# A change to a kernel

A Trainium2 kernel in Tile for eight cores. Each change is traced through the code before it is run; then its result is given, and at the end why.

## The inputs

From the reference program:

~~~python
kernel_name = 'mk_adj_resnorm_d1_adj_r2_e8f7cf'
~~~

The reference program's inputs, by name, type and shape, before any split over the cores:

~~~text
x: bfloat16 [32, 256, 384]
adj: bfloat16 [32, 256, 256]
L0_gnn_wq: bfloat16 [384, 384]
L0_gnn_bq: bfloat16 [384]
L0_gnn_wk: bfloat16 [384, 384]
L0_gnn_bk: bfloat16 [384]
L0_gnn_wv: bfloat16 [384, 384]
L0_gnn_bv: bfloat16 [384]
L0_gnn_wo: bfloat16 [384, 384]
L0_gnn_bo: bfloat16 [384]
L0_gnn_w1: bfloat16 [384, 1536]
L0_gnn_b1: bfloat16 [1536]
L0_gnn_w2: bfloat16 [1536, 384]
L0_gnn_b2: bfloat16 [384]
L0_gnn_alpha1: bfloat16 [384]
L0_gnn_gamma1: bfloat16 [384]
L0_gnn_alpha2: bfloat16 [384]
L0_gnn_gamma2: bfloat16 [384]
~~~

## The kernel

This version passes the check below.

~~~python
from concourse import mybir
from concourse.libnrt import PhysicalAddress, get_fabric, logical_to_physical_core_id
BF = mybir.dt.bfloat16
F32 = mybir.dt.float32
ACT = mybir.ActivationFunctionType
ALU = mybir.AluOpType
NB, T, D, H, DH, F = 4, 256, 384, 8, 48, 1536
TOK = NB * T
SCALE = DH ** -0.5
ORDERED = {mybir.EngineType.PE, mybir.EngineType.Activation, mybir.EngineType.DVE, mybir.EngineType.Pool}
OUT_WEIGHT = 1500
PRIORITY = ()
LAG = {"PE": dict(PE=65, ACT=197, DVE=197, POOL=200), "ACT": dict(PE=168, ACT=100, DVE=150, POOL=65),
       "DVE": dict(PE=168, ACT=130, DVE=127, POOL=156), "POOL": dict(PE=168, ACT=75, DVE=72, POOL=105)}
BANK = 2048
CAPS = {"s": 4, "mm": 3, "tp": 3}
STOPS = ((0, 1), (2, 3), (4, 5))
SUM_MIN, SUM_MAX, ADJ_MAX = 1e-12, 1e30, 40.0
class Op:
    pass
class Schedule:
    def __init__(self):
        self.ops, self.spec, self.tiles, self.arrival, self.order = [], {}, {}, {}, []
        self.psum, self.bank = None, {}
    def op(self, eng, dur, fn, reads, writes, uses=(), table=None, boost=0):
        o = Op()
        o.eng, o.dur, o.fn, o.reads, o.writes, o.table, o.boost = eng, dur, fn, list(reads), list(writes), table, boost
        o.temps = [k for k in dict.fromkeys([*reads, *writes, *uses])]
        self.ops.append(o)
    def prepare(self):
        ops = self.ops
        writers, users = {}, {}
        for i, o in enumerate(ops):
            o.i = i
            o.temps = [k for k in o.temps if k in self.spec]
            for k in o.temps:
                users.setdefault(k, []).append(i)
            for k in o.writes:
                writers.setdefault(k, []).append(i)
        for o in ops:
            o.pre = {w for k in o.reads for w in writers.get(k, ()) if w != o.i}
            o.ready0 = max([self.arrival.get(k, 0) for k in o.reads] + [0])
        phases = sorted({o.table for o in ops if o.table is not None})
        for a, b in zip(phases, phases[1:]):
            last = {o.i for o in ops if o.table == a}
            feed = {j for i in last for j in ops[i].pre if ops[j].eng == "PE"}
            for o in ops:
                if o.table == b:
                    o.pre |= last
                    for j in list(o.pre):
                        if ops[j].eng == "PE":
                            ops[j].pre |= feed
        self.post = [[] for _ in ops]
        for o in ops:
            for p in o.pre:
                self.post[p].append(o.i)
        rank = [None] * len(ops)
        def longest(i):
            if rank[i] is None:
                rank[i] = ops[i].dur + 100 + ops[i].boost + max([longest(j) for j in self.post[i]] + [0])
            return rank[i]
        for i in range(len(ops)):
            longest(i)
        self.users, self.phases = users, phases
        return rank
    def place(self, rank):
        ops, users, post, spec = self.ops, self.users, self.post, self.spec
        free = {o.eng: 0 for o in ops}
        end = [None] * len(ops)
        ready = [o.ready0 for o in ops]
        held, left, rings = {}, {k: len(u) for k, u in users.items()}, {}
        banks, count = [0] * 8, {k: 0 for k in CAPS}
        waiting = [len(o.pre) for o in ops]
        avail = {i for i in range(len(ops)) if not waiting[i]}
        loaded = self.phases[0]
        stops = {f"mine{n}": g for g in STOPS for n in g}
        done = {}
        self.order = []
        while avail:
            best = {}
            for i in avail:
                o = ops[i]
                t = max(free[o.eng], ready[i])
                need = {}
                for k in o.temps:
                    if k not in held:
                        pool, _, _, tag, bufs = spec[k]
                        if pool is None:
                            if count[tag] + bufs > CAPS[tag] or (tag != "s" and count["mm"] + count["tp"] > 3):
                                t = None
                                break
                            w = self.choose(banks, bufs, t)
                            if w is None:
                                t = None
                                break
                            t = max([t] + banks[w:w + bufs])
                            continue
                        ring = rings.setdefault(tag, [])
                        j = len(ring) + need.get(tag, 0) - bufs
                        need[tag] = need.get(tag, 0) + 1
                        if j >= 0:
                            if j >= len(ring) or ring[j][0] is None:
                                t = None
                                break
                            t = max(t, ring[j][0] + 160)
                if t is None:
                    continue
                if o.table not in (None, loaded):
                    t += 1300
                best.setdefault(o.eng, []).append((t, -rank[i], i))
            if not best:
                return None
            choice = None
            for l in best.values():
                t0 = min(l)[0]
                r, t, i = min((r, t, i) for t, r, i in l if t <= t0 + 60)
                if choice is None or t < choice[0]:
                    choice = t, i
            t, i = choice
            o = ops[i]
            if o.table is not None:
                loaded = o.table
            for k in o.temps:
                if k not in held:
                    held[k] = [None]
                    pool, _, _, tag, bufs = spec[k]
                    if pool is None:
                        w = self.bank[k] = self.choose(banks, bufs, t)
                        banks[w:w + bufs] = [None] * bufs
                        count[tag] += bufs
                    else:
                        rings[tag].append(held[k])
            o.start = t
            end[i] = free[o.eng] = t + o.dur
            for k in o.temps:
                left[k] -= 1
                if not left[k]:
                    e = held[k][0] = max(end[u] for u in users[k])
                    pool, _, _, tag, bufs = spec[k]
                    if pool is None:
                        w = self.bank[k]
                        banks[w:w + bufs] = [e + 168] * bufs
                        count[tag] -= bufs
            g = stops.get(o.writes[0])
            if g:
                done[o.writes[0]] = end[i]
                if all(f"mine{n}" in done for n in g):
                    free["POOL"] = max(free["POOL"], max(done[f"mine{n}"] for n in g) + 300)
            self.order.append(i)
            avail.discard(i)
            lag = LAG[o.eng]
            for j in post[i]:
                ready[j] = max(ready[j], end[i] + lag[ops[j].eng])
                waiting[j] -= 1
                if not waiting[j]:
                    avail.add(j)
        return max(end)
    @staticmethod
    def choose(banks, n, t):
        best = None
        for w in range(0, 8, n):
            if n == 2:
                if banks[w] is None or banks[w + 1] is None:
                    continue
                e = max(banks[w], banks[w + 1])
                key = max(t, e), -e
            else:
                if banks[w] is None:
                    continue
                key = max(t, banks[w]), banks[w ^ 1] is not None, -banks[w]
            if best is None or key < best[0]:
                best = key, w
        return None if best is None else best[1]
    def in_order(self):
        for o in self.ops:
            o.temps = [k for k in o.temps if k in self.spec]
        self.order = list(range(len(self.ops)))
        turn = {"s": 0, "mm": 4, "tp": 6}
        for k, (pool, _, _, tag, n) in self.spec.items():
            if pool is None:
                self.bank[k] = turn[tag]
                turn[tag] = (turn[tag] + n) % 4 if tag == "s" else turn[tag] ^ 1
    def position(self, key):
        return next(n for n, i in enumerate(self.order) if key in self.ops[i].writes)
    def emit(self, a, b):
        for i in self.order[a:b]:
            o = self.ops[i]
            for k in o.temps:
                if k not in self.tiles:
                    pool, shape, dt, tag, bufs = self.spec[k]
                    name = "t_" + k.replace(".", "_")
                    if pool is None:
                        self.tiles[k] = self.psum.tile(shape, dt, name=name, bufs=1, offset=self.bank[k] * BANK)
                    else:
                        self.tiles[k] = pool.tile(shape, dt, name=name, tag=tag, bufs=bufs)
            o.fn()
def input_shard_spec():
    c = ("core_a", "core_b", "hbm")
    return {"x": (c, None, None), "adj": (c, None, None)}
def kernel(tc, ins, outs):
    nc = tc.nc
    out = outs[0]
    g = {k[7:]: v for k, v in ins.items() if k.startswith("L0_gnn_")}
    x, adj = ins["x"], ins["adj"]
    xf = x[:, :, :].rearrange("b t d -> (b t) d")
    with (
        tc.sbuf_pool(name="const", bufs=1) as cp,
        tc.sbuf_pool(name="work", bufs=2) as wp,
        tc.psum_pool(name="psum", bufs=1) as psum,
    ):
        xt = cp.tile([128, 8, D], BF, name="xt")
        wqk = wp.tile([128, 2, 3, D], BF, name="wqk", tag="pT")
        wq, wk = wqk[:, 0], wqk[:, 1]
        wv = cp.tile([128, 3, D], BF, name="wv")
        wo = cp.tile([128, 3, D], BF, name="wo")
        w1 = cp.tile([128, 3, F], BF, name="w1")
        w2 = cp.tile([128, 12, D], BF, name="w2")
        ad = cp.tile([128, NB, 2, T], BF, name="ad")
        R = cp.tile([8, 128], BF, name="R")
        R2 = cp.tile([18, 128], BF, name="R2")
        warm = cp.tile([128, 512], BF, name="warm")
        eps = cp.tile([128, 2], F32, name="eps")
        ident = cp.tile([128, 128], BF, name="ident")
        ones = cp.tile([128, 128], BF, name="ones")
        wqp = cp.tile([128, 3, H, 64], BF, name="wqp")
        wkp = cp.tile([128, 3, H, 64], BF, name="wkp")
        va = cp.tile([128, 8, H, 50], BF, name="va")
        mhalf = cp.tile([128, 2], F32, name="mhalf")
        kw = {k: g[k][:, :].rearrange("(c p) f -> p c f", p=128) for k in ("wq", "wk", "wv", "wo", "w1", "w2")}
        xk = xf.rearrange("(n p) d -> p n d", p=128)
        nc.vector.memset(warm[:], 0.0)
        nc.vector.memset(R[:], 0.0)
        nc.gpsimd.memset(ones[:], 1.0)
        for i, (v_, e_) in enumerate((("bq", nc.sync), ("bk", nc.scalar))):
            e_.dma_start(out=R[4 * i:4 * i + 4, :].rearrange("q (j e) -> q j e", j=2)[:, :, 0:DH],
                         in_=g[v_][:].rearrange("(q j d) -> q j d", q=4, j=2))
        nc.sync.dma_start(out=xt[:, 0:4], in_=xk[:, 0:4])
        nc.scalar.dma_start(out=wq, in_=kw["wq"])
        nc.sync.dma_start(out=wk, in_=kw["wk"])
        nc.gpsimd.affine_select(out=ident[:], in_=ones[:], compare_op=ALU.is_equal, fill=0.0,
                                base=0, pattern=[[-1, 128]], channel_multiplier=1)
        for (v_, a, n) in (("bv", 8, 3), ("gamma1", 11, 3), ("b1", 14, 12)):
            nc.gpsimd.dma_start(out=R2[a - 8:a - 8 + n, :], in_=g[v_][:].rearrange("(n p) -> n p", p=128))
        nc.sync.dma_start(out=wv[:], in_=kw["wv"])
        nc.sync.dma_start(out=ad[:, 0:2], in_=adj[0:2, :, :].rearrange("b (n p) k -> p b n k", p=128))
        nc.sync.dma_start(out=xt[:, 4:8], in_=xk[:, 4:8])
        nc.sync.dma_start(out=ad[:, 2:4], in_=adj[2:4, :, :].rearrange("b (n p) k -> p b n k", p=128))
        nc.sync.dma_start(out=wo[:], in_=kw["wo"])
        rows = {}
        def load_row(v_):
            t_ = cp.tile([128, D], BF, name="r_" + v_)
            nc.sync.dma_start(out=t_[:], in_=g[v_][:].unsqueeze(0).broadcast_to([128, D]))
            rows[v_] = t_
        for v_ in ("bo", "alpha1", "gamma1", "b2"):
            load_row(v_)
        nc.sync.dma_start(out=w1[:], in_=kw["w1"])
        for v_ in ("alpha2", "gamma2"):
            load_row(v_)
        nc.sync.dma_start(out=w2[:], in_=kw["w2"])
        nc.vector.memset(wqp[:, :, :, DH:64], 0.0)
        nc.vector.memset(wkp[:, :, :, DH:64], 0.0)
        nc.vector.memset(va[:, :, :, DH:DH + 1], 1.0)
        nc.vector.memset(mhalf[:], -0.5)
        nc.vector.memset(eps[:, 0:1], 1e-6)
        nc.vector.memset(eps[:, 1:2], 1e-5)
        cols = cp.tile([128, 8], F32, name="cols")
        cols2 = cp.tile([128, 18], F32, name="cols2")
        bqs = cp.tile([128, 4], F32, name="bqs")
        bvb = cp.tile([128, 3, 128], BF, name="bvb")
        qT = [cp.tile([128, 4, 512], BF, name=f"qT{i}") for i in range(2)]
        kT = [cp.tile([128, 4, 512], BF, name=f"kT{i}") for i in range(2)]
        ea = [cp.tile([128, 2, T], BF, name=f"ea{b}") for b in range(NB)]
        recips = cp.tile([128, 8, H], F32, name="recips")
        xT = [cp.tile([128, 3, 512], BF, name=f"xT{i}") for i in range(2)]
        x1T = [cp.tile([128, 3, 512], BF, name=f"x1T{i}") for i in range(2)]
        xb = [cp.tile([128, D], BF, name=f"xb{i}") for i in range(8)]
        x1b = xb
        xg = [cp.tile([128, D], BF, name=f"xg{i}") for i in range(8)]
        every = cp.tile([128, 56, D], BF, name="every")
        mine = cp.tile([128, 8, D], BF, name="mine")
        junk = cp.tile([128, 1], F32, name="junk")
        bad = cp.tile([128, 1], F32, name="bad")
        bads = cp.tile([128, 8, 1], F32, name="bads")
        badi = cp.tile([128, 1], mybir.dt.int32, name="badi")
        rbo = cp.tile([128, D], BF, name="rbo")
        PE, AC, DV, PO = "PE", "ACT", "DVE", "POOL"
        sch = Schedule()
        sch.psum = psum
        cur = [sch]
        class Tiles:
            def __getitem__(self, k):
                return cur[0].tiles[k]
        tl = Tiles()
        def op(*a_, **k_):
            cur[0].op(*a_, **k_)
        def temp(key, pool, shape, dt, tag, bufs):
            cur[0].spec[key] = (pool, shape, dt, tag, bufs)
        for k, t in dict(x0=3200, wq=4050, wk=5000, R=5200, wv=5900, ad0=6700, x1=7900, ad1=8700, wo=9600, R2=9700,
                         bo=9900, alpha1=10200, gamma1=10500, b2=10800, w1=14400, alpha2=14700, gamma2=15000,
                         w2=18600).items():
            sch.arrival[k] = t
        def matmuls(lst):
            for dst, l, r, st, sp in lst:
                nc.tensor.matmul(dst, l, r, start=st, stop=sp)
        def warm_up(k):
            temp("warm", None, [128, 2, 512], F32, "s", 2)
            op(PE, 3550, lambda: matmuls([(tl["warm"][:, i % 2, :], warm[:, 0:128], warm[:], True, True)
                                          for i in range(k)]), (), ["warm"], boost=1e9)
        def setup():
            op(DV, 369, lambda: nc.vector.tensor_copy(wqp[:, :, :, 0:DH], wq.rearrange("p c (h e) -> p c h e", h=H)),
               ["wq"], ["wqp"])
            op(DV, 369, lambda: nc.vector.tensor_copy(wkp[:, :, :, 0:DH], wk.rearrange("p c (h e) -> p c h e", h=H)),
               ["wk"], ["wkp"])
            temp("c1", None, [128, 8], BF, "tp", 1)
            op(PE, 112, lambda: nc.tensor.transpose(tl["c1"][:], R[:], ident[0:8, 0:8]), ["R"], ["c1"])
            def f():
                nc.vector.tensor_copy(cols[:], tl["c1"][:])
                nc.vector.tensor_scalar(bqs[:], cols[:, 0:4], SCALE, None, ALU.mult)
            op(DV, 410, f, ["c1"], ["cols"])
            temp("c2", None, [128, 18], BF, "tp", 1)
            op(PE, 112, lambda: nc.tensor.transpose(tl["c2"][:], R2[:], ident[0:18, 0:18]), ["R2"], ["c2"])
            def f2():
                nc.vector.tensor_copy(cols2[:], tl["c2"][:])
                nc.vector.tensor_copy(bvb[:], tl["c2"][:, 0:3].unsqueeze(2).broadcast_to([128, 3, 128]))
            op(DV, 600, f2, ["c2"], ["cols2"])
            temp("rc", None, [128, D], F32, "mm", 1)
            op(PE, 592, lambda: matmuls([(tl["rc"][:], bvb[:, c, :], wo[:, c, :], c == 0, c == 2) for c in range(3)]),
               ["cols2", "wo"], ["rc"])
            op(DV, 469, lambda: nc.vector.tensor_tensor(rbo[:], tl["rc"][:], rows["bo"][:], ALU.add), ["rc", "bo"], ["rbo"])
        def residual(n):
            op(PO, 864, lambda: nc.gpsimd.tensor_tensor(xb[n][:], xt[:, n], rbo[:], ALU.add), [f"x{n // 4}", "rbo"], [f"xb{n}"])
        def x_transpose(n):
            t = f"xt{n}"
            temp(t, None, [128, 3, 128], BF, "tp", 1)
            def f():
                for c in range(3):
                    nc.tensor.transpose(tl[t][:, c, :], xt[:, n, c * 128:(c + 1) * 128], ident[:])
            op(PE, 230, f, [f"x{n // 4}"], [t])
            dst = xT[n // 4][:, :, (n % 4) * 128:(n % 4 + 1) * 128]
            if n % 2:
                op(AC, 371, lambda: nc.scalar.copy(dst, tl[t][:]), [t], [f"xT{n}"])
            else:
                op(DV, 265, lambda: nc.vector.tensor_copy(dst, tl[t][:]), [t], [f"xT{n}"])
            residual(n)
            op(PO, 864, lambda: nc.gpsimd.tensor_tensor(xg[n][:], xt[:, n], rows["gamma2"][:], ALU.add),
               [f"x{n // 4}", "gamma2"], [f"xg{n}"])
        def adj_transpose(b):
            t = f"at{b}"
            temp(t, None, [128, 2, 2, 128], BF, "tp", 1)
            def f():
                for kt in range(2):
                    for qt in range(2):
                        nc.tensor.transpose(tl[t][:, kt, qt, :], ad[:, b, qt, kt * 128:(kt + 1) * 128], ident[:])
            op(PE, 265, f, [f"ad{b // 2}"], [t])
            op(AC, 478, lambda: nc.scalar.activation(ea[b][:], tl[t][:].rearrange("p k n t -> p k (n t)"), ACT.Exp),
               [t], [f"ea{b}"], table=0)
        def qk(hf, pr):
            t = f"qk{hf}{pr}"
            for i, (w_, k) in enumerate(((wqp, "wqp"), (wkp, "wkp"))):
                temp(f"{t}.{i}", None, [128, 512], F32, "s", 1)
                op(PE, 790, lambda i=i, w_=w_: matmuls([
                    (tl[f"{t}.{i}"][:], w_[:, c, 2 * pr:2 * pr + 2, :].rearrange("p h e -> p (h e)"), xT[hf][:, c, :],
                     c == 0, c == 2) for c in range(3)]), [f"xT{n}" for n in range(4 * hf, 4 * hf + 4)] + [k], [f"{t}.{i}"])
            op(AC, 571, lambda: nc.scalar.activation(qT[hf][:, pr], tl[f"{t}.0"][:], ACT.Identity, bias=bqs[:, pr:pr + 1],
                                                     scale=SCALE), [f"{t}.0", "cols"], [f"qT{hf}{pr}"])
            op(DV, 658, lambda: nc.vector.tensor_scalar(kT[hf][:, pr], tl[f"{t}.1"][:], cols[:, 4 + pr:5 + pr], None,
                                                        ALU.add), [f"{t}.1", "cols"], [f"kT{hf}{pr}"])
        def vproj(n):
            t = f"v{n}"
            temp(t, None, [128, D], F32, "mm", 1)
            op(PE, 592, lambda: matmuls([(tl[t][:], xT[n // 4][:, c, (n % 4) * 128:(n % 4 + 1) * 128], wv[:, c, :],
                                          c == 0, c == 2) for c in range(3)]), [f"xT{n}", "wv"], [t])
            op(AC, 371, lambda: nc.scalar.copy(va[:, n, :, 0:DH], tl[t][:].rearrange("p (h e) -> p h e", h=H)),
               [t], [f"va{n}"])
        def scores(b, pr):
            t, e, p = f"s{b}{pr}", f"e{b}{pr}", f"pT{b}"
            o = b % 2 * T
            temp(t, None, [128, 2, 512], F32, "s", 2)
            temp(e, wp, [128, 2, 512], BF, "e_", 2)
            temp(p, wp, [128, H, 2, T], BF, "pT", 2)
            q_, k_ = qT[b // 2], kT[b // 2]
            op(PE, 380, lambda: matmuls([
                (tl[t][:, j, kt * 256:(kt + 1) * 256], k_[64 * j:64 * j + 64, pr, o + kt * 128:o + kt * 128 + 128],
                 q_[64 * j:64 * j + 64, pr, o:o + T], True, True) for kt in range(2) for j in range(2)]),
               [f"qT{b // 2}{pr}", f"kT{b // 2}{pr}"], [t])
            op(AC, 904, lambda: nc.scalar.activation(tl[e][:], tl[t][:], ACT.Exp), [t], [e], table=(0, 0, 0, 2)[b])
            op(DV, 602, lambda: nc.vector.tensor_tensor(
                tl[p][:, 2 * pr:2 * pr + 2].rearrange("p j k t -> p j (k t)"), tl[e][:],
                ea[b][:].rearrange("p k t -> p (k t)").unsqueeze(1).broadcast_to([128, 2, 512]), ALU.mult),
               [e, f"ea{b}"], [f"{p}.{pr}"], uses=[p])
        def rstd(src, key, out, scale, e, act):
            temp("v" + out, wp, [128, 1], F32, "rv", 4)
            temp(out, wp, [128, 1], F32, "rr", 4)
            v_ = "v" + out
            if act:
                op(AC, 188, lambda: nc.scalar.activation(tl[v_][:], src(), ACT.Sqrt, bias=eps[:, e:e + 1], scale=scale),
                   [key], [v_], table=6)
                op(DV, 75, lambda: nc.vector.reciprocal(tl[out][:], tl[v_][:]), [v_], [out])
            else:
                def f():
                    nc.gpsimd.tensor_scalar(tl[v_][:], src(), scale, (1e-6, 1e-5)[e], ALU.mult, ALU.add)
                    nc.gpsimd.tensor_tensor(tl[out][:], tl[v_][:], mhalf[:, 0:1], ALU.pow)
                op(PO, 761, f, [key], [out], uses=[v_])
        def square_sum(y, q, w):
            temp("q" + w, wp, [128, D], BF, "sq", 2)
            temp(w, wp, [128, 1], F32, "ssq", 4)
            op(AC, 506, lambda: nc.scalar.activation(tl["q" + w][:], tl[y][:], ACT.Square, accum_out=tl[w][:]),
               [y], ["q" + w, w])
        def attend(n):
            b, qt = n // 2, n % 2
            p, pc, c_, ct, tp1, tp2, po, y, xn = (f"{k}{n}" for k in
                                                  ("pT", "pc", "ctx", "ctxT", "tpa", "tpb", "po", "y", "xn"))
            p = f"pT{b}"
            temp(pc, None, [128, H, 49], F32, "mm", 1)
            temp(c_, wp, [128, H, DH], BF, "ctx", 3)
            for g_ in range(2):
                op(PE, 200, lambda g_=g_: matmuls([
                    (tl[pc][:, h, :], tl[p][:, h, kt, qt * 128:(qt + 1) * 128], va[:, 2 * b + kt, h, 0:49], kt == 0, kt == 1)
                    for h in range(4 * g_, 4 * g_ + 4) for kt in range(2)]),
                   [f"{p}.{2 * g_}", f"{p}.{2 * g_ + 1}", f"va{2 * b}", f"va{2 * b + 1}"], [pc], uses=[p])
            def f():
                rs = recips[:, n, :]
                nc.vector.reciprocal(rs, tl[pc][:, :, 48])
                nc.vector.tensor_tensor(tl[c_][:], tl[pc][:, :, 0:DH], rs.unsqueeze(2).broadcast_to([128, H, DH]), ALU.mult)
            op(DV, 711, f, [pc], [c_, f"rec{n}"])
            temp(tp1, None, [128, 3, 128], BF, "tp", 1)
            temp(ct, wp, [128, 3, 128], BF, "ctxT", 3)
            def f2():
                c2 = tl[c_][:].rearrange("p h e -> p (h e)")
                for c in range(3):
                    nc.tensor.transpose(tl[tp1][:, c, :], c2[:, c * 128:(c + 1) * 128], ident[:])
            op(PE, 200, f2, [c_], [tp1])
            op(AC, 371, lambda: nc.scalar.copy(tl[ct][:], tl[tp1][:]), [tp1], [ct])
            temp(po, None, [128, D], F32, "mm", 1)
            temp(y, wp, [128, D], BF, "y", 3)
            op(PE, 592, lambda: matmuls([(tl[po][:], tl[ct][:, c, :], wo[:, c, :], c == 0, c == 2) for c in range(3)]),
               [ct, "wo"], [po])
            op(DV, 469, lambda: nc.vector.tensor_tensor(tl[y][:], tl[po][:], xb[n][:], ALU.add), [po, f"xb{n}"], [y])
            square_sum(y, None, f"ssa{n}")
            rstd(lambda: tl[f"ssa{n}"][:], f"ssa{n}", f"ra{n}", 1.0 / D, 0, False)
            temp(xn, wp, [128, D], BF, "xn", 3)
            op(DV, 529, lambda: nc.vector.scalar_tensor_tensor(tl[xn][:], tl[y][:], tl[f"ra{n}"][:], rows["alpha1"][:],
                                                               ALU.mult, ALU.mult), [y, f"ra{n}", "alpha1"], [xn])
            x1 = f"x1_{n}"
            temp(x1, wp, [128, D], BF, "x1", 3)
            op(DV, 269, lambda: nc.vector.tensor_tensor(tl[x1][:], tl[xn][:], rows["gamma1"][:], ALU.add),
               [xn, "gamma1"], [x1])
            op(PO, 864, lambda: nc.gpsimd.tensor_tensor(x1b[n][:], tl[x1][:], rows["b2"][:], ALU.add), [x1, "b2"], [f"x1b{n}"])
            temp(tp2, None, [128, 3, 128], BF, "tp", 1)
            def f3():
                for c in range(3):
                    nc.tensor.transpose(tl[tp2][:, c, :], tl[x1][:, c * 128:(c + 1) * 128], ident[:])
            op(PE, 200, f3, [x1], [tp2])
            op(AC, 371, lambda: nc.scalar.copy(x1T[n // 4][:, :, (n % 4) * 128:(n % 4 + 1) * 128], tl[tp2][:]),
               [tp2], [f"x1T{n}"])
        GROUPS = ((0, 1), (2, 3), (4, 5), (6, 7))
        def ff1(gr):
            w = 256
            h = f"hT{gr}"
            temp(h, wp, [128, 12, w], BF, "hT", 2)
            src = x1T[gr // 2][:, :, gr % 2 * 256:(gr % 2 + 1) * 256]
            def part(t, m0):
                for m in range(m0, m0 + 2):
                    matmuls([(tl[t][:, m - m0, :], w1[:, c, m * 128:(m + 1) * 128], src[:, c], c == 0, c == 2)
                             for c in range(3)])
            for m0 in range(0, 12, 2):
                t = f"f{gr}_{m0}"
                temp(t, None, [128, 2, w], F32, "s", 1)
                op(PE, 787, lambda t=t, m0=m0: part(t, m0), [f"x1T{n}" for n in GROUPS[gr]] + ["w1"], [t])
                for m in range(m0, m0 + 2):
                    op(AC, 358, lambda m=m, m0=m0, t=t: nc.scalar.activation(
                        tl[h][:, m, :], tl[t][:, m - m0, :], ACT.Silu, bias=cols2[:, 6 + m:7 + m]),
                       [t, "cols2"], [f"{h}.{m}"], uses=[h], table=(1, 3, 3, 3)[gr])
        def ff2(n):
            gr, i = n // 2, n % 2
            h, pz, y2, v1, v, st, mv = f"hT{gr}", f"pz{n}", f"y2{n}", f"va2_{n}", f"vv{n}", f"st{n}", f"mv{n}"
            temp(pz, None, [128, D], F32, "mm", 1)
            for m0 in range(0, 12, 4):
                op(PE, 788, lambda m0=m0: matmuls([
                    (tl[pz][:], tl[h][:, m, i * 128:(i + 1) * 128], w2[:, m, :], m == 0, m == 11) for m in range(m0, m0 + 4)]),
                   [f"{h}.{m}" for m in range(m0, m0 + 4)] + ["w2"] + [f"{pz}.{m0 - 4}"] * (m0 > 0),
                   [f"{pz}.{m0}"] + [pz] * (m0 == 8), uses=[h, pz])
            for k, tag in ((y2, "y2"), (v1, "v1"), (v, "v")):
                temp(k, wp, [128, D], BF, tag, 2)
            act = n > 5
            op(DV, 469, lambda: nc.vector.tensor_tensor(tl[y2][:], tl[pz][:], x1b[n][:], ALU.add),
               [pz, f"x1b{n}"], [y2])
            square_sum(y2, None, f"ssb{n}")
            rstd(lambda: tl[f"ssb{n}"][:], f"ssb{n}", f"rb{n}", 1.0 / D, 0, act)
            op(DV, 269, lambda: nc.vector.tensor_tensor(tl[v1][:], tl[y2][:], rows["alpha2"][:], ALU.mult), [y2, "alpha2"], [v1])
            op(DV, 529, lambda: nc.vector.scalar_tensor_tensor(tl[v][:], tl[v1][:], tl[f"rb{n}"][:], xg[n][:], ALU.mult, ALU.add),
               [v1, f"rb{n}", f"xg{n}"], [v])
            temp(st, wp, [128, 6], F32, "st", 2)
            temp(mv, wp, [128, 2], F32, "mv", 3)
            def f():
                nc.vector.bn_stats(tl[st][:], tl[v][:])
                nc.vector.bn_aggr(tl[mv][:], tl[st][:])
            op(DV, 670, f, [v], [mv], uses=[st])
            rstd(lambda: tl[mv][:, 1:2], mv, f"rl{n}", 1.0, 1, act)
            op(DV, 290, lambda: nc.vector.tensor_scalar(mine[:, n, :], tl[v][:], tl[mv][:, 0:1], tl[f"rl{n}"][:],
                                                        ALU.subtract, ALU.mult), [v, mv, f"rl{n}"], [f"mine{n}"],
               boost=OUT_WEIGHT * (8 - n))
        def check():
            temp("okr", wp, [128, 8 * H], F32, "okr", 1)
            temp("oks", wp, [128, 1], F32, "oks", 1)
            temp("okb", wp, [128, 2], BF, "okb", 1)
            temp("okm", None, [128, 2], F32, "mm", 1)
            temp("amax", wp, [128, NB], F32, "amax", 1)
            temp("okq", wp, [128, 8 * H], F32, "okq", 1)
            temp("oka", wp, [128, NB], F32, "oka", 1)
            for b in range(NB):
                op(DV, 602, lambda b=b: nc.vector.tensor_reduce(
                    tl["amax"][:, b:b + 1], ad[:, b].rearrange("p n k -> p (n k)"), mybir.AxisListType.X, ALU.max,
                    apply_absolute_value=True), [f"ad{b // 2}"], ["amax"])
            def f():
                r = recips[:].rearrange("p n h -> p (n h)")
                nc.vector.tensor_scalar(tl["okr"][:], r, SUM_MAX ** -1, None, ALU.is_ge)
                nc.vector.scalar_tensor_tensor(tl["okq"][:], r, SUM_MIN ** -1, tl["okr"][:], ALU.is_le, ALU.mult)
                nc.vector.tensor_reduce(tl["oks"][:], tl["okq"][:], mybir.AxisListType.X, ALU.min)
                nc.vector.tensor_scalar(tl["oka"][:], tl["amax"][:], ADJ_MAX, None, ALU.is_le)
                nc.vector.tensor_copy(tl["okb"][:, 0:1], tl["oks"][:])
                nc.vector.tensor_reduce(tl["okb"][:, 1:2], tl["oka"][:], mybir.AxisListType.X, ALU.min)
            op(DV, 900, f, ["amax"] + [f"rec{n}" for n in range(8)], ["okb"], uses=["okr", "okq", "oks", "oka"])
            op(PE, 60, lambda: matmuls([(tl["okm"][:], ones[:], tl["okb"][:], True, True)]), ["okb"], ["okm"])
            def f2():
                nc.vector.tensor_reduce(bad[:], tl["okm"][:], mybir.AxisListType.X, ALU.add)
                nc.vector.tensor_scalar(bad[:], bad[:], 255.5, None, ALU.is_lt)
            op(DV, 300, f2, ["okm"], ["bad"])
        def safe_scores(b):
            p = f"pT{b}"
            temp(p, wp, [128, H, 2, T], BF, "pT", 2)
            o = b % 2 * T
            q_, k_ = qT[b // 2], kT[b // 2]
            for qt in range(2):
                for pr in range(4):
                    u = f"{b}{qt}{pr}"
                    temp("s" + u, None, [128, 2, 512], F32, "s", 2)
                    temp("l" + u, wp, [128, 2, T], F32, "y2", 2)
                    temp("m" + u, wp, [128, 2], F32, "ssq", 4)
                    temp("e" + u, wp, [128, 2, T], BF, "e_", 2)
                    temp("t" + u, None, [128, 2, 2, 128], BF, "tp", 1)
                    def f(u=u, qt=qt, pr=pr):
                        for j in range(2):
                            nc.tensor.matmul(tl["s" + u][:, j, 0:T], q_[64 * j:64 * j + 64, pr, o + qt * 128:o + qt * 128 + 128],
                                             k_[64 * j:64 * j + 64, pr, o:o + T], start=True, stop=True)
                    op(PE, 300, f, [], ["s" + u])
                    def f(u=u, qt=qt):
                        l, m = tl["l" + u], tl["m" + u]
                        nc.vector.tensor_tensor(l[:], tl["s" + u][:, :, 0:T],
                                                ad[:, b, qt].unsqueeze(1).broadcast_to([128, 2, T]), ALU.add)
                        nc.vector.tensor_reduce(m[:], l[:], mybir.AxisListType.X, ALU.max)
                        nc.vector.tensor_tensor(l[:], l[:], m[:].unsqueeze(2).broadcast_to([128, 2, T]), ALU.subtract)
                    op(DV, 1600, f, ["s" + u], ["l" + u], uses=["m" + u])
                    op(AC, 600, lambda u=u: nc.scalar.activation(tl["e" + u][:], tl["l" + u][:], ACT.Exp),
                       ["l" + u], ["e" + u], table=0)
                    def f(u=u):
                        for j in range(2):
                            for kt in range(2):
                                nc.tensor.transpose(tl["t" + u][:, j, kt, :], tl["e" + u][:, j, kt * 128:(kt + 1) * 128],
                                                    ident[:])
                    op(PE, 300, f, ["e" + u], ["t" + u])
                    op(DV, 500, lambda u=u, qt=qt, pr=pr: nc.vector.tensor_copy(
                        tl[p][:, 2 * pr:2 * pr + 2, :, qt * 128:(qt + 1) * 128], tl["t" + u][:]), ["t" + u], [f"{p}.{pr}"], uses=[p])
        warm_up(7)
        setup()
        for n in range(8):
            x_transpose(n)
        for b in range(NB):
            adj_transpose(b)
        for hf in range(2):
            for pr in range(4):
                qk(hf, pr)
        for n in range(8):
            vproj(n)
        for b in range(NB):
            for pr in range(4):
                scores(b, pr)
        for n in range(8):
            attend(n)
        for gr in range(4):
            ff1(gr)
        for n in range(8):
            ff2(n)
        op(AC, 188, lambda: nc.scalar.activation(junk[:], eps[:, 0:1], ACT.Sqrt), [], ["junk"], table=6, boost=20000)
        check()
        rank = sch.prepare()
        if PRIORITY:
            rank = [-PRIORITY.index(i) for i in range(len(rank))]
        sch.place(rank)
        ov = out[:, :, :].rearrange("(r b) (t p) d -> r p (b t) d", b=NB, p=128)
        fabric = get_fabric()
        pieces = ((0, 2), (2, 4), (4, 5), (5, 6), (6, 7), (7, 8))
        def exchange(cc, pieces, which, first_use, own, eng, etype):
            for gi in which:
                lo, hi = pieces[gi]
                own.dma_start(out=ov[0, :, lo:hi], in_=mine[:, lo:hi, :])
            for arm in tc.SwitchCoreId(list({mybir.EngineType.Pool, etype})):
                rank = arm.logical % 8
                first = arm.logical - rank
                def address(r):
                    return PhysicalAddress.from_phys(logical_to_physical_core_id(first + r, arm.node_id_4),
                                                     node_id=arm.node_id_4)
                def mask(r):
                    me, to = address(r), address(0)
                    return fabric.reachable_engines(me.rid, int(me.se_id), to.rid, int(to.se_id))
                for gi in which:
                    lo, hi = pieces[gi]
                    w = hi - lo
                    slot = lambda a, b: every[:, lo * 7 + (a - 1) * w:lo * 7 + (b - 1) * w, :]
                    last = hi == 8 and len(cc.sems) > len(pieces)
                    parts = ((1, 5, gi), (5, 8, len(pieces))) if last else ((1, 8, gi),)
                    if rank:
                        to = address(0)
                        (si,) = [s_ for a, b, s_ in parts if a <= rank < b]
                        cc.remote_dma(slot(rank, rank + 1), mine[:, lo:hi, :], remote_sem=cc.sems[si], pid=to.pnc,
                                      routing_id=to.rid, dma_engine_mask=mask(rank))
                        continue
                    if first_use and gi == which[0]:
                        cc.wait_entry_barrier(synchronizes=[every[:]])
                    for a, b, s_ in parts:
                        cc.wait_inc(cc.sems[s_], sum(bin(mask(r)).count("1") for r in range(a, b)), acquire=[slot(a, b)])
                        got = slot(a, b).rearrange("p (r t) d -> p r t d", t=w)
                        for t in range(w):
                            eng.dma_start(out=ov[a:b, :, lo + t].rearrange("r p d -> p r d"), in_=got[:, :, t])
        groups = ([0], [1], [2, 3], [4, 5])
        chip = [list(range(8))]
        with tc.collective(replica_groups=chip, shared_outs=[every[:], bads[:]], sems=len(pieces) + 2) as cc:
            done = 0
            for which in groups:
                end = 1 + max(sch.position(f"mine{n}") for n in range(pieces[which[-1]][1]))
                with tc.manual_schedule(engines=ORDERED):
                    sch.emit(done, end)
                done = end
                if which == groups[-1]:
                    cc.remote_dma_broadcast_einops(bads[:], bad[:], remote_sem=cc.sems[len(pieces) + 1],
                                                   repeat="R p f -> S p R f")
                exchange(cc, pieces, which, which == [0], nc.scalar if which[0] == 4 else nc.sync, nc.sync, mybir.EngineType.SP)
            cc.wait_inc(cc.sems[len(pieces) + 1], 16, acquire=[bads[:]])
        nc.vector.tensor_reduce(badi[:], bads[:].rearrange("p r f -> p (r f)"), mybir.AxisListType.X, ALU.max)
        flag = nc.values_load(badi[0:1, 0:1], engines=(mybir.EngineType.PE, mybir.EngineType.Activation, mybir.EngineType.DVE,
                                                      mybir.EngineType.Pool), min_val=0, max_val=1)
        with tc.If(flag > 0, preferred_fallthrough_block=False):
            slow = cur[0] = Schedule()
            slow.psum = psum
            for n in range(8):
                residual(n)
            for b in range(NB):
                safe_scores(b)
                attend(2 * b)
                attend(2 * b + 1)
            for gr in range(4):
                ff1(gr)
                ff2(2 * gr)
                ff2(2 * gr + 1)
            slow.in_order()
            slow.emit(0, len(slow.order))
            whole = ((0, 8),)
            with tc.collective(replica_groups=chip, shared_outs=[every[:]], sems=1) as cc:
                exchange(cc, whole, [0], True, nc.gpsimd, nc.gpsimd, mybir.EngineType.Pool)
~~~

## The check

Each version is built for the chip and then run in the instruction-level simulator with its race detector on. The run must end, and the outputs must be finite and agree with the reference within bounds. A version can fail by a data race, a semaphore race, a deadlock, NaN or inf, wrong values, a read of memory that it has not written, or a refusal by the build. The simulator fills memory that was never written with NaN and refuses most reads of bytes that still belong to an earlier tile. Tile gives a tile its slot at its first write; tiles of one tag take their slots in the order in which the code first writes them, while other ready work may be reordered; a deadlock over slots is found when the kernel is built. The race detector takes semaphore waits and drains, with what follows from them, as order. Queue order serves between TensorE's matmuls and transposes, except in the row-tile case below; on another engine it does not order a compute instruction's write after an earlier compute instruction's read, whatever the distance. It also counts as data races, when nothing orders them, two engines on one PSUM bank and 32-partition quadrant, reads included; two matmuls from different row tiles of one tiling mode into one bank and quadrant; and two Pool instructions in which different Q7 cores both read or both write the same 16 partitions, the cores being counted from each operand's start partition. A wait on an engine's compute instruction covers its earlier compute instructions. Most reads of SBUF or PSUM bytes last written under another tensor's name are refused, padding included.

## Change 1, to the kernel above

~~~diff
--- before.py
+++ after.py
@@ -13,7 +13,7 @@
 LAG = {"PE": dict(PE=65, ACT=197, DVE=197, POOL=200), "ACT": dict(PE=168, ACT=100, DVE=150, POOL=65),
        "DVE": dict(PE=168, ACT=130, DVE=127, POOL=156), "POOL": dict(PE=168, ACT=75, DVE=72, POOL=105)}
 BANK = 2048
-CAPS = {"s": 4, "mm": 3, "tp": 3}
+CAPS = {"s": 6, "mm": 3, "tp": 3}
 STOPS = ((0, 1), (2, 3), (4, 5))
 SUM_MIN, SUM_MAX, ADJ_MAX = 1e-12, 1e30, 40.0
 class Op:
@@ -82,18 +82,18 @@
                 o = ops[i]
                 t = max(free[o.eng], ready[i])
                 need = {}
+                taken = banks
                 for k in o.temps:
                     if k not in held:
                         pool, _, _, tag, bufs = spec[k]
                         if pool is None:
-                            if count[tag] + bufs > CAPS[tag] or (tag != "s" and count["mm"] + count["tp"] > 3):
+                            need[tag] = need.get(tag, 0) + bufs
+                            w = self.choose(taken, bufs, t)
+                            if w is None or count[tag] + need[tag] > CAPS[tag]:
                                 t = None
                                 break
-                            w = self.choose(banks, bufs, t)
-                            if w is None:
-                                t = None
-                                break
-                            t = max([t] + banks[w:w + bufs])
+                            t = max([t] + taken[w:w + bufs])
+                            taken = taken[:w] + [None] * bufs + taken[w + bufs:]
                             continue
                         ring = rings.setdefault(tag, [])
                         j = len(ring) + need.get(tag, 0) - bufs
@@ -209,8 +209,8 @@
         tc.psum_pool(name="psum", bufs=1) as psum,
     ):
         xt = cp.tile([128, 8, D], BF, name="xt")
-        wqk = wp.tile([128, 2, 3, D], BF, name="wqk", tag="pT")
-        wq, wk = wqk[:, 0], wqk[:, 1]
+        wq = cp.tile([128, 3, D], BF, name="wq")
+        wk = cp.tile([128, 3, D], BF, name="wk")
         wv = cp.tile([128, 3, D], BF, name="wv")
         wo = cp.tile([128, 3, D], BF, name="wo")
         w1 = cp.tile([128, 3, F], BF, name="w1")
@@ -222,21 +222,24 @@
         eps = cp.tile([128, 2], F32, name="eps")
         ident = cp.tile([128, 128], BF, name="ident")
         ones = cp.tile([128, 128], BF, name="ones")
-        wqp = cp.tile([128, 3, H, 64], BF, name="wqp")
-        wkp = cp.tile([128, 3, H, 64], BF, name="wkp")
         va = cp.tile([128, 8, H, 50], BF, name="va")
         mhalf = cp.tile([128, 2], F32, name="mhalf")
         kw = {k: g[k][:, :].rearrange("(c p) f -> p c f", p=128) for k in ("wq", "wk", "wv", "wo", "w1", "w2")}
         xk = xf.rearrange("(n p) d -> p n d", p=128)
         nc.vector.memset(warm[:], 0.0)
-        nc.vector.memset(R[:], 0.0)
+        nc.vector.memset(R[:].rearrange("q (a g e) -> q a g e", a=4, g=2)[:, :, 0], 1.0)
+        nc.vector.memset(R[:].rearrange("q (a g e) -> q a g e", a=4, g=2)[:, :, 1], 0.0)
         nc.gpsimd.memset(ones[:], 1.0)
-        for i, (v_, e_) in enumerate((("bq", nc.sync), ("bk", nc.scalar))):
-            e_.dma_start(out=R[4 * i:4 * i + 4, :].rearrange("q (j e) -> q j e", j=2)[:, :, 0:DH],
-                         in_=g[v_][:].rearrange("(q j d) -> q j d", q=4, j=2))
         nc.sync.dma_start(out=xt[:, 0:4], in_=xk[:, 0:4])
-        nc.scalar.dma_start(out=wq, in_=kw["wq"])
-        nc.sync.dma_start(out=wk, in_=kw["wk"])
+        nc.scalar.dma_start(out=wq[:], in_=kw["wq"])
+        nc.sync.dma_start(out=wk[:], in_=kw["wk"])
+        for i, v_ in enumerate(("bq", "bk")):
+            bh = g[v_][:].rearrange("(h d) -> h d", h=H)
+            nc.scalar.dma_start(out=R[3 * i:3 * i + 2, :].rearrange("q (a e) -> q a e", a=4),
+                         in_=bh[:, 0:32].rearrange("(q a) e -> q a e", q=2))
+            for j in range(2):
+                nc.scalar.dma_start(out=R[3 * i + 2:3 * i + 3, :].rearrange("q (a g e) -> q a g e", a=4, g=2)[:, :, j],
+                             in_=bh[4 * j:4 * j + 4, 32:DH].unsqueeze(0))
         nc.gpsimd.affine_select(out=ident[:], in_=ones[:], compare_op=ALU.is_equal, fill=0.0,
                                 base=0, pattern=[[-1, 128]], channel_multiplier=1)
         for (v_, a, n) in (("bv", 8, 3), ("gamma1", 11, 3), ("b1", 14, 12)):
@@ -257,17 +260,15 @@
         for v_ in ("alpha2", "gamma2"):
             load_row(v_)
         nc.sync.dma_start(out=w2[:], in_=kw["w2"])
-        nc.vector.memset(wqp[:, :, :, DH:64], 0.0)
-        nc.vector.memset(wkp[:, :, :, DH:64], 0.0)
         nc.vector.memset(va[:, :, :, DH:DH + 1], 1.0)
         nc.vector.memset(mhalf[:], -0.5)
         nc.vector.memset(eps[:, 0:1], 1e-6)
         nc.vector.memset(eps[:, 1:2], 1e-5)
         cols = cp.tile([128, 8], F32, name="cols")
         cols2 = cp.tile([128, 18], F32, name="cols2")
-        bqs = cp.tile([128, 4], F32, name="bqs")
+        bqs = cp.tile([128, 3], F32, name="bqs")
         bvb = cp.tile([128, 3, 128], BF, name="bvb")
-        qT = [cp.tile([128, 4, 512], BF, name=f"qT{i}") for i in range(2)]
+        qT = [cp.tile([128, 3, 512], BF, name=f"qT{i}") for i in range(2)]
         kT = [cp.tile([128, 4, 512], BF, name=f"kT{i}") for i in range(2)]
         ea = [cp.tile([128, 2, T], BF, name=f"ea{b}") for b in range(NB)]
         recips = cp.tile([128, 8, H], F32, name="recips")
@@ -307,16 +308,13 @@
             op(PE, 3550, lambda: matmuls([(tl["warm"][:, i % 2, :], warm[:, 0:128], warm[:], True, True)
                                           for i in range(k)]), (), ["warm"], boost=1e9)
         def setup():
-            op(DV, 369, lambda: nc.vector.tensor_copy(wqp[:, :, :, 0:DH], wq.rearrange("p c (h e) -> p c h e", h=H)),
-               ["wq"], ["wqp"])
-            op(DV, 369, lambda: nc.vector.tensor_copy(wkp[:, :, :, 0:DH], wk.rearrange("p c (h e) -> p c h e", h=H)),
-               ["wk"], ["wkp"])
             temp("c1", None, [128, 8], BF, "tp", 1)
             op(PE, 112, lambda: nc.tensor.transpose(tl["c1"][:], R[:], ident[0:8, 0:8]), ["R"], ["c1"])
             def f():
                 nc.vector.tensor_copy(cols[:], tl["c1"][:])
-                nc.vector.tensor_scalar(bqs[:], cols[:, 0:4], SCALE, None, ALU.mult)
-            op(DV, 410, f, ["c1"], ["cols"])
+                nc.vector.tensor_scalar(bqs[:], cols[:, 0:3], SCALE, None, ALU.mult)
+                nc.vector.tensor_scalar(cols[:, 7:8], cols[:, 6:7], -1.0, 1.0, ALU.mult, ALU.add)
+            op(DV, 590, f, ["c1"], ["cols"])
             temp("c2", None, [128, 18], BF, "tp", 1)
             op(PE, 112, lambda: nc.tensor.transpose(tl["c2"][:], R2[:], ident[0:18, 0:18]), ["R2"], ["c2"])
             def f2():
@@ -354,17 +352,27 @@
             op(PE, 265, f, [f"ad{b // 2}"], [t])
             op(AC, 478, lambda: nc.scalar.activation(ea[b][:], tl[t][:].rearrange("p k n t -> p k (n t)"), ACT.Exp),
                [t], [f"ea{b}"], table=0)
-        def qk(hf, pr):
-            t = f"qk{hf}{pr}"
-            for i, (w_, k) in enumerate(((wqp, "wqp"), (wkp, "wkp"))):
+        def block(w_, c, g_):
+            if g_ < 2:
+                return w_[:, c].rearrange("p (h d) -> p h d", h=H)[:, 4 * g_:4 * g_ + 4, 0:32]
+            return w_[:, c].rearrange("p (g a d) -> p a g d", g=2, a=4)[:, :, :, 32:DH]
+        def qk(hf, g_):
+            t = f"qk{hf}{g_}"
+            for i, (w_, k) in enumerate(((wq, "wq"), (wk, "wk"))):
                 temp(f"{t}.{i}", None, [128, 512], F32, "s", 1)
                 op(PE, 790, lambda i=i, w_=w_: matmuls([
-                    (tl[f"{t}.{i}"][:], w_[:, c, 2 * pr:2 * pr + 2, :].rearrange("p h e -> p (h e)"), xT[hf][:, c, :],
-                     c == 0, c == 2) for c in range(3)]), [f"xT{n}" for n in range(4 * hf, 4 * hf + 4)] + [k], [f"{t}.{i}"])
-            op(AC, 571, lambda: nc.scalar.activation(qT[hf][:, pr], tl[f"{t}.0"][:], ACT.Identity, bias=bqs[:, pr:pr + 1],
-                                                     scale=SCALE), [f"{t}.0", "cols"], [f"qT{hf}{pr}"])
-            op(DV, 658, lambda: nc.vector.tensor_scalar(kT[hf][:, pr], tl[f"{t}.1"][:], cols[:, 4 + pr:5 + pr], None,
-                                                        ALU.add), [f"{t}.1", "cols"], [f"kT{hf}{pr}"])
+                    (tl[f"{t}.{i}"][:], block(w_, c, g_), xT[hf][:, c, :], c == 0, c == 2) for c in range(3)]),
+                   [f"xT{n}" for n in range(4 * hf, 4 * hf + 4)] + [k], [f"{t}.{i}"])
+            op(AC, 571, lambda: nc.scalar.activation(qT[hf][:, g_], tl[f"{t}.0"][:], ACT.Identity, bias=bqs[:, g_:g_ + 1],
+                                                     scale=SCALE), [f"{t}.0", "cols"], [f"qT{hf}{g_}"])
+            bias = cols[:, 3 + g_:4 + g_]
+            if g_ < 2:
+                op(DV, 658, lambda: nc.vector.tensor_scalar(kT[hf][:, g_], tl[f"{t}.1"][:], bias, None, ALU.add),
+                   [f"{t}.1", "cols"], [f"kT{hf}{g_}"])
+                return
+            for j in range(2):
+                op(DV, 658, lambda j=j: nc.vector.tensor_scalar(kT[hf][:, 2 + j], tl[f"{t}.1"][:], bias, cols[:, 6 + j:7 + j],
+                                                                ALU.add, ALU.mult), [f"{t}.1", "cols"], [f"kT{hf}{2 + j}"])
         def vproj(n):
             t = f"v{n}"
             temp(t, None, [128, D], F32, "mm", 1)
@@ -372,22 +380,33 @@
                                           c == 0, c == 2) for c in range(3)]), [f"xT{n}", "wv"], [t])
             op(AC, 371, lambda: nc.scalar.copy(va[:, n, :, 0:DH], tl[t][:].rearrange("p (h e) -> p h e", h=H)),
                [t], [f"va{n}"])
-        def scores(b, pr):
-            t, e, p = f"s{b}{pr}", f"e{b}{pr}", f"pT{b}"
+        def scores(b, g_):
+            p = f"pT{b}"
             o = b % 2 * T
-            temp(t, None, [128, 2, 512], F32, "s", 2)
-            temp(e, wp, [128, 2, 512], BF, "e_", 2)
             temp(p, wp, [128, H, 2, T], BF, "pT", 2)
             q_, k_ = qT[b // 2], kT[b // 2]
-            op(PE, 380, lambda: matmuls([
-                (tl[t][:, j, kt * 256:(kt + 1) * 256], k_[64 * j:64 * j + 64, pr, o + kt * 128:o + kt * 128 + 128],
-                 q_[64 * j:64 * j + 64, pr, o:o + T], True, True) for kt in range(2) for j in range(2)]),
-               [f"qT{b // 2}{pr}", f"kT{b // 2}{pr}"], [t])
-            op(AC, 904, lambda: nc.scalar.activation(tl[e][:], tl[t][:], ACT.Exp), [t], [e], table=(0, 0, 0, 2)[b])
-            op(DV, 602, lambda: nc.vector.tensor_tensor(
-                tl[p][:, 2 * pr:2 * pr + 2].rearrange("p j k t -> p j (k t)"), tl[e][:],
-                ea[b][:].rearrange("p k t -> p (k t)").unsqueeze(1).broadcast_to([128, 2, 512]), ALU.mult),
-               [e, f"ea{b}"], [f"{p}.{pr}"], uses=[p])
+            ts = [f"s{b}{2 * g_ + i}" for i in range(2)]
+            for t in ts:
+                temp(t, None, [128, 2, 512], F32, "s", 2)
+            def f():
+                for kt in range(2):
+                    for last in range(2):
+                        for a_ in range(4):
+                            r = slice(32 * a_, 32 * a_ + 32)
+                            nc.tensor.matmul(tl[ts[a_ // 2]][:, a_ % 2, kt * 256:(kt + 1) * 256],
+                                             k_[r, 2 + g_ if last else g_, o + kt * 128:o + kt * 128 + 128],
+                                             q_[r, 2 if last else g_, o:o + T], start=not last, stop=bool(last))
+            h_ = b // 2
+            op(PE, 530, f, [f"qT{h_}{g_}", f"qT{h_}2", f"kT{h_}{g_}", f"kT{h_}{2 + g_}"], ts)
+            for pr in (2 * g_, 2 * g_ + 1):
+                t, e = f"s{b}{pr}", f"e{b}{pr}"
+                temp(e, wp, [128, 2, 512], BF, "e_", 2)
+                op(AC, 904, lambda t=t, e=e: nc.scalar.activation(tl[e][:], tl[t][:], ACT.Exp), [t], [e],
+                   table=(0, 0, 0, 2)[b])
+                op(DV, 602, lambda e=e, pr=pr: nc.vector.tensor_tensor(
+                    tl[p][:, 2 * pr:2 * pr + 2].rearrange("p j k t -> p j (k t)"), tl[e][:],
+                    ea[b][:].rearrange("p k t -> p (k t)").unsqueeze(1).broadcast_to([128, 2, 512]), ALU.mult),
+                   [e, f"ea{b}"], [f"{p}.{pr}"], uses=[p])
         def rstd(src, key, out, scale, e, act):
             temp("v" + out, wp, [128, 1], F32, "rv", 4)
             temp(out, wp, [128, 1], F32, "rr", 4)
@@ -540,9 +559,13 @@
                     temp("e" + u, wp, [128, 2, T], BF, "e_", 2)
                     temp("t" + u, None, [128, 2, 2, 128], BF, "tp", 1)
                     def f(u=u, qt=qt, pr=pr):
-                        for j in range(2):
-                            nc.tensor.matmul(tl["s" + u][:, j, 0:T], q_[64 * j:64 * j + 64, pr, o + qt * 128:o + qt * 128 + 128],
-                                             k_[64 * j:64 * j + 64, pr, o:o + T], start=True, stop=True)
+                        for last in range(2):
+                            for j in range(2):
+                                a_, g_ = 2 * pr % 4 + j, pr // 2
+                                r = slice(32 * a_, 32 * a_ + 32)
+                                nc.tensor.matmul(tl["s" + u][:, j, 0:T],
+                                                 q_[r, 2 if last else g_, o + qt * 128:o + qt * 128 + 128],
+                                                 k_[r, 2 + g_ if last else g_, o:o + T], start=not last, stop=bool(last))
                     op(PE, 300, f, [], ["s" + u])
                     def f(u=u, qt=qt):
                         l, m = tl["l" + u], tl["m" + u]
@@ -568,13 +591,13 @@
         for b in range(NB):
             adj_transpose(b)
         for hf in range(2):
-            for pr in range(4):
-                qk(hf, pr)
+            for g_ in range(3):
+                qk(hf, g_)
         for n in range(8):
             vproj(n)
         for b in range(NB):
-            for pr in range(4):
-                scores(b, pr)
+            for g_ in range(2):
+                scores(b, g_)
         for n in range(8):
             attend(n)
         for gr in range(4):
~~~

### Trace

**Step 1. Hunks in order.**
- `CAPS["s"]` 4 → 6.
- `place`: trial bank map `taken`, per-tag `need`; the `mm+tp` limit is gone.
- `wqk` (tag "pT") becomes `wq`, `wk` in `cp`; `wqp`, `wkp` and their memsets and copies go.
- `R`: two strided memsets, six bias DMAs on the scalar queue.
- `bqs` 4 → 3 columns, `qT` 4 → 3 blocks; `cols[:, 7:8]` is computed.
- `qk`: three blocks; K's third is written twice under masks.
- `scores`: one PE op for four heads, two "s" tiles, 32-row matmuls accumulating in pairs.
- `safe_scores`: the same split for two heads.
- Driver loops: `range(3)` and `range(2)`.

**Step 2. Bank choice in `place`.** A `scores` op has temps `ts`, two tiles of 2 banks. Trip 1: need 2, `choose(banks, 2, t)` gives an aligned pair. Trip 2: need 4, and `taken` marks that pair None, so another pair results. With `count["s"]` at 2, 2+4 = 6 passes; at 3 it fails and the op waits.

At commit `choose(banks, bufs, t)` runs again with the larger t. Can it pick a pair that is not free at t? Two pairs with release time at most t exist, and the key `max(t, e), -e` prefers such pairs; the first is marked None before the second call. Both picks are free. A bank becomes numeric only when `left[k]` is zero, so every user of the old tile already stands earlier in the order. The emitted order therefore has no slot cycle.

**Step 3. Can `place` run dry?** It would return None, and `sch.position("mine…")` would raise. Two free aligned pairs are needed for `scores`. Holders that depend on later scores are the `pc` tiles, taken at `g_=0` of `attend` and needing `pT.2` and `pT.3`. The pair `pc0`, `pc1` can spoil at most two aligned pairs, leaving two, which is enough. Three spoiled pairs would need a third such `pc` from another batch started before the first batch's `g_=1`. The ranks (`boost=OUT_WEIGHT * (8 - n)`) favour lower batches, so this looks unlikely, though a full schedule cannot be formed by hand. `mm` ≤ 3 and `tp` ≤ 3 leave at least two banks for the single-bank tiles of `ff1`. This remains a small risk.

**Step 4. `wq`, `wk` and space.** The new tiles add 2 × 2304 B; `wqp`, `wkp` removed 2 × 3072 B; `qT` shrinks by 2 × 1024 B. The total falls. Tag "pT" now holds only the pT tiles. `wq[:]` and `wk[:]` are written by whole-tile DMAs before any matmul, and all 384 columns are filled.

**Step 5. `R` and the masks.** Row view (a=4, g=2, e=16): one memset sets g=0 to 1.0, the other g=1 to 0.0; 4·2·16 = 128, so all bytes of 8 rows are written. DMA for i=0: rows 0–1 take `bh[:, 0:32]` as [2,4,32]; row q is heads 4q…4q+3. Row 2, j=0: [1,4,16] from heads 0–3 dims 32:48; j=1: heads 4–7. For i=1 these are rows 3–5. Rows 6 and 7 keep the mask.

After the transpose, `cols[:, 6]` is 1 where g=0, and `cols[:, 7]` is overwritten with 1 − mask. That write reads `cols[:, 6:7]`, just written on the same engine; the VectorE page of the Trainium skill says that AWS's compiler treats a same-engine read-after-write as needing a semaphore. `cols` is a tile, whose read-after-write Tile tracks and waits for. Each DMA follows the memsets by the same tracking on `R`. Indices used: `cols[:, 3+g_]` 3…5, `bqs` 0…2. All in range.

**Step 6. `qk` operands.** `block(w, c, 0)`: [128,4,32], head step 48, 128 columns. `g_=2`: "p (g a d) -> p a g d" then 32:48 gives [128,4,2,16], also 128 columns, steps 48, 192, 1. Column 32a+16g+d is head 4g+a, dim 32+d, which agrees with the row-2 bias layout. Is a stationary operand of three free dims legal? The SBUF page describes an operand as a start address and step/count pairs in a 4-D layout, where every later dim is an element step along the partition; three free dims fit that. The builder's own shape check is not printed, so some risk stays.

K's third block: `tensor_scalar(…, bias, cols[:, 6+j:7+j], add, mult)`; two fp32 pointer scalars of one dtype, one PSUM input, SBUF output. Legal. Keys `kT{hf}2` and `kT{hf}3` both have writers; both read `.1`, so its bank is held until the second.

**Step 7. `scores` values.** For g_=0, a_=1: first matmul rows 32–63, K block 0 by Q block 0: head 1 dims 0:32. Second: K block 2 (mask keeps g=0) by Q block 2: head 1 dims 32:48, while head 5's rows are multiplied by zero. For g_=1, a_=3: block 1 is head 7 dims 0:32; K block 3 keeps g=1, head 7's rest. Sum over 48 dims, exact. Heads land at `ts[a_//2]`, j = a_%2, hence head 2·pr+j, which is what the multiply into `2*pr:2*pr+2` expects.

**Step 8. Row tiles and banks in `scores`.** Do different row tiles meet in one bank? The tile is [128,2,512] F32, 4096 B, so j selects a bank. a_=0: `ts[0]` bank 0; a_=1: bank 1; a_=2, 3: the two banks of `ts[1]`. Four row tiles, four banks, on each trip of kt and last. Within one bank the order is kt=0 first/last, then kt=1 first/last, all from one row tile, and only one group is open. The kt=1 `start` clears bits over the bank, not data (PSUM page of the Trainium skill), and the kt=0 columns are already complete.

On reuse of a bank by another row tile, the earlier score tile has an ACT reader, whose release the new tile awaits; that reader awaited the matmuls. The tile `warm` has no reader, but it is a 128-row write in a different tiling mode, followed in queue order. Exp of `ts[0]` may run while a_=2, 3 finish, in other banks.

**Step 9. `safe_scores`.** pr=0: a_=0, 1, g_=0; pr=1: `2*pr%4` = 2, so a_=2, 3; pr=2: a_=0, 1, g_=1; pr=3: a_=2, 3, g_=1. Bank j holds one row tile. Operands are swapped: Q stationary [32,128], K moving [32,256]. Legal and correct. `in_order` banks: "s" pairs 0 and 2 in turn, unchanged.

**Step 10. Phase code.** One PE op now feeds two Exps. `feed` for phase 0 is the set of scores ops of batches 0–2 with the adjacency transposes; `ff1` of group 0 waits for them, none of which depends on it. For phase 2, `feed` is batch 3's two ops. No cycle arises.

**Step 11. Weighing.** No value, race or space fault was found. The riskiest new access is the four row tiles writing at once, closed by `tl[ts[a_ // 2]][:, a_ % 2, …]`, one bank per row tile. What remains is the multi-dim stationary operand in the build and an unworked schedule stall. The forecast is that this version passes.

Verdict before the run: it passes the check (chance of passing: 77 in 100).

### Result

The version was refused by the build.

~~~text
AssertionError: matmul: the stationary operand (lhsT) lowers to [[1152, 128], [48, 4], [1, 32]], which must be a [K, M] pattern with exactly one free dimension (got 3 dims including the partition dim); slice or rearrange lhsT so its free dims merge (the compiler back end: "RHS AP can only have one free dimension")
~~~

## Trying a fix

Step 6 of the trace asked about this operand and called it legal. The message's [[1152, 128], [48, 4], [1, 32]] is `block` for `g_ < 2`: row 3·384 = 1152, head step 48, four heads, 32 elements. The build wants one free dimension. The third block, [4, 2, 16] with steps 48, 192, 1, cannot merge either. Both slices come from the changed `block`, which took the place of the padded copies. A repair can supply 128 consecutive columns per block and chunk. Narrower matmuls would split each output over partitions; copying the columns once into packed tiles keeps the three blocks, the bias rows and the masks. Three copies per weight do it, because heads 0 to 3 and 4 to 7 interleave in the third block. The stationary slices of `scores` and `safe_scores` already have one free dimension.

~~~diff
--- before.py
+++ after.py
@@ -223,4 +223,6 @@
         ident = cp.tile([128, 128], BF, name="ident")
         ones = cp.tile([128, 128], BF, name="ones")
+        wqp = cp.tile([128, 3, D], BF, name="wqp")
+        wkp = cp.tile([128, 3, D], BF, name="wkp")
         va = cp.tile([128, 8, H, 50], BF, name="va")
         mhalf = cp.tile([128, 2], F32, name="mhalf")
@@ -308,5 +310,13 @@
             op(PE, 3550, lambda: matmuls([(tl["warm"][:, i % 2, :], warm[:, 0:128], warm[:], True, True)
                                           for i in range(k)]), (), ["warm"], boost=1e9)
+        def pack(dst, src):
+            heads = src[:].rearrange("p c (h d) -> p c h d", h=H)
+            nc.vector.tensor_copy(dst[:, :, 0:256].rearrange("p c (h e) -> p c h e", h=H), heads[:, :, :, 0:32])
+            tail = dst[:, :, 256:384].rearrange("p c (a g e) -> p c a g e", a=4, g=2)
+            for j in range(2):
+                nc.vector.tensor_copy(tail[:, :, :, j], heads[:, :, 4 * j:4 * j + 4, 32:DH])
         def setup():
+            op(DV, 700, lambda: pack(wqp, wq), ["wq"], ["wqp"])
+            op(DV, 700, lambda: pack(wkp, wk), ["wk"], ["wkp"])
             temp("c1", None, [128, 8], BF, "tp", 1)
             op(PE, 112, lambda: nc.tensor.transpose(tl["c1"][:], R[:], ident[0:8, 0:8]), ["R"], ["c1"])
@@ -354,10 +364,8 @@
                [t], [f"ea{b}"], table=0)
         def block(w_, c, g_):
-            if g_ < 2:
-                return w_[:, c].rearrange("p (h d) -> p h d", h=H)[:, 4 * g_:4 * g_ + 4, 0:32]
-            return w_[:, c].rearrange("p (g a d) -> p a g d", g=2, a=4)[:, :, :, 32:DH]
+            return w_[:, c, 128 * g_:128 * g_ + 128]
         def qk(hf, g_):
             t = f"qk{hf}{g_}"
-            for i, (w_, k) in enumerate(((wq, "wq"), (wk, "wk"))):
+            for i, (w_, k) in enumerate(((wqp, "wqp"), (wkp, "wkp"))):
                 temp(f"{t}.{i}", None, [128, 512], F32, "s", 1)
                 op(PE, 790, lambda i=i, w_=w_: matmuls([
~~~

Each stationary slice is now 128 adjacent columns, one free dimension. The copies have at most four dimensions per side, fill all 384 columns of each chunk and keep column 32a+16g+d. The packed tiles add 2 × 2304 B per partition, about 1 KiB more than the passing kernel held, which should fit. What the refusal may still hide is a stall of `place` or a fault in the 32-row matmuls, so passing is likely but not sure. Chance of passing: 77 in 100.

The patched version passed the check.

The run confirms that packed columns are accepted and that nothing else in this version fails the check; it was not run on a chip. The patch cures the fault. It brings packing copies back, six on VectorE where the kernel before the change had two, and the separate hunks stay untested alone. "called it legal" overstates step 6, which wrote "three free dims fit that" and left "some risk"; its "Legal." stands in the `tensor_scalar` paragraph.

## Why change 1 failed

The rule comes from the message: a matmul's stationary operand must be `[K, M]` with exactly one free dimension once its dims are merged. Before the change, `wqp[:, c, 2 * pr:2 * pr + 2, :]` took two heads padded to 64, 128 adjacent columns that merge into one. The removed copies into `wqp` and `wkp` were what made the operand legal.

On a chip. The build refuses this version, so no program exists and nothing reaches a chip.

The trace in hindsight. Step 6 wrote out the patterns correctly and asked the deciding question. It answered from the SBUF page's general operand layout, which describes how operands are encoded; that a pattern can be encoded does not mean that the builder accepts it for lhsT, so the question was not closed. Step 11 named the remaining risk correctly but put it below a pass.

The printed code held a hint: the old kernel paid for the `wqp` and `wkp` copies, and its other matmuls have a stationary operand that reduces to one free dim. The diff removed that packing. The exact limit is the one that the message states.

Step 4's sum holds: 4608 B added for `wq` and `wk`, against 6144 B and 2048 B removed. It rightly counts nothing freed for `wqk`, which shared the slots of the larger pT tiles. The patched version shows no second fault in the score or mask logic, and the stall that step 3 feared did not occur in it.

To carry over. When a change drops a packing copy and feeds a sliced weight straight to a matmul, reduce the stationary operand to its step/count pairs: the build accepts only one free dimension after merging, so a slice that takes only part of each of several heads (32 of 48) is refused.
